# A change to a kernel

A Trainium2 kernel in Tile for eight cores. Each change is traced through the code before it is run; then its result is given, and at the end why.

## The inputs

From the reference program:

~~~python
kernel_name = 'mk_perceiver_d1_seqx_r4_5e67eb'
~~~

The reference program's inputs, by name, type and shape, before any split over the cores:

~~~text
x: bfloat16 [1, 128, 256]
ctx_1024: bfloat16 [1, 12544, 256]
L0_xattn_Wq: bfloat16 [256, 1024]
L0_xattn_Wk: bfloat16 [256, 1024]
L0_xattn_Wv: bfloat16 [256, 1024]
L0_xattn_Wo: bfloat16 [1024, 256]
L0_attn_W_qkv: bfloat16 [768, 256]
L0_attn_proj: bfloat16 [16, 16, 128]
L0_attn_W_out: bfloat16 [256, 256]
L0_attn_b_out: bfloat16 [256]
L0_ffn_gate_w: bfloat16 [16, 256]
L0_ffn_w1: bfloat16 [16, 256, 1024]
L0_ffn_w2: bfloat16 [16, 1024, 256]
~~~

## The kernel

This version passes the check below. Parts that the changes do not touch are left out, as marked.

~~~python
import concourse.bass as bass
from concourse import mybir
BF = mybir.dt.bfloat16
F32 = mybir.dt.float32
ALU = mybir.AluOpType
ACT = mybir.ActivationFunctionType
ENG = mybir.EngineType
MESH = ("core_a", "core_b", "hbm")
GROUPS = [list(range(8))]
NT = 12
E1 = 65
# ... lines 12 to 19 stand in the diff
    }
def kernel(tc, ins, outs):
    nc = tc.nc
    x_d = ins["x"]
    ctx_d = ins["ctx_1024"]
    out_d = outs[0]
    pid = nc.partition_id()
# ... lines 27 to 49 stand in the diff
        lneps = cp.tile([128, 1], F32, name="lneps")
        nc.vector.memset(lneps[:], -18.420680743952367)
        warm = cp.tile([128, 512], BF, name="warm")
# ... lines 53 to 56 left out
        n2 = cp.tile([128, NT + 1], F32, name="n2")
        sc = cp.tile([128, NT + 1], F32, name="sc")
        qn_all = cp.tile([128, 8, 1], F32, name="qn_all")
        fl_all = cp.tile([128, 8, 1], F32, name="fl_all")
        flag = cp.tile([1, 1], mybir.dt.int32, name="flag")
        ident = cp.tile([128, 128], BF, name="ident")
# ... lines 63 to 70 stand in the diff
        wqk16 = cp.tile([16, 4, 256], BF, name="wqk16")
        wvg = cp.tile([48, 256], BF, name="wvg")
        proj_sb = cp.tile([16, 2, 128], BF, name="proj_sb")
# ... lines 74 to 76 left out
        wo_sb = cp.tile([128, 8, 256], BF, name="wo_sb")
# ... lines 78 to 83 left out
        slot = cp.tile([128, 16, 32], F32, name="slot")
        slotT = cp.tile([64, 8], F32, name="slotT")
        slot_own = cp.tile([128, 2, 10], F32, name="slot_own")
# ... lines 87 to 92 stand in the diff
            for s in range(2):
                nc.sync.dma_start(out=wqk16[:, 2 * s:2 * s + 2, :],
                                  in_=wqkv[bass.ds(pid * 32 + 256 * s, 32), :].rearrange("(h j) d -> j h d", j=16))
            nc.sync.dma_start(out=wvg[0:32, :], in_=wqkv[bass.ds(pid * 32 + 512, 32), :])
            nc.sync.dma_start(out=wvg[32:48, :], in_=ins["L0_ffn_gate_w"][:, :])
            nc.sync.dma_start(out=proj_sb[:], in_=ins["L0_attn_proj"].rearrange("h j f -> j h f"))
# ... lines 99 to 109 stand in the diff
                                    fill=0.0, base=0, channel_multiplier=-1)
            nc.gpsimd.iota(iota_e[:], pattern=[[1, 16]], base=0, channel_multiplier=0)
# ... lines 112 to 116 left out
            nc.gpsimd.tensor_copy(out=slot_own[:], in_=slot[:, bass.ds(pid * 2, 2), 0:10])
# ... lines 118 to 122 left out
        def rstd_of(src, name, st=None):
            if st is None:
                st = wp.tile([128, 6], F32, name=name + "_st", tag=name + "_st")
                nc.vector.bn_stats(out=st[:], in_=src)
# ... lines 127 to 129 left out
            nc.scalar.activation(out=lnv[:], in_=mv[:, 1:2], func=ACT.Ln, bias=eps[:])
            rstd = wp.tile([128, 1], F32, name=name + "_rs", tag=name + "_rs")
# ... lines 132 to 138 stand in the diff
        wgT = cp.tile([128, 2, 16], BF, name="wgT")
        bg = cp.tile([1, 16], BF, name="bg")
        recv = [wp.tile([128, 8, E1], BF, name=f"recv{h}") for h in range(2)]
        part = [wp.tile([128, 8, E1], BF, name=f"part{h}") for h in range(2)]
# ... lines 143 to 145 left out
        def exchange(dst, src, **kw):
            with tc.collective(replica_groups=GROUPS, shared_outs=[dst], sems=1) as cc:
                inc = cc.remote_dma_broadcast_einops(dst, src, remote_sem=cc.sems[0], **kw)
                cc.wait_inc(cc.sems[0], inc, acquire=[dst])
        with tc.psum_pool(name="pa", bufs=1) as pa, tc.manual_schedule(engines={ENG.PE, ENG.DVE, ENG.Activation, ENG.Pool, ENG.SP}):
            with tc.psum_pool(name="ps", bufs=1) as ps:
                def dummy(n):
                    wps = pa.tile([128, 512], F32, name="wps", tag="u", bufs=2)
                    for _ in range(n):
                        nc.tensor.matmul(wps[:], lhsT=warm[:, 0:128], rhs=warm[:], start=True, stop=True)
                def ctx_transpose(t0, n, act=False, tag="u"):
                    ct_ps = pa.tile([128, 2, 512], BF, name="ct_ps", tag=tag, bufs=2 if tag == "u" else 1)
                    for j in range(n):
                        for c in range(2):
                            nc.tensor.transpose(ct_ps[:, c, 128 * j:128 * j + 128], ctx_sb[:, t0 + j, 128 * c:128 * c + 128], ident[:])
                    if act:
# ... lines 162 to 197 stand in the diff
                        nc.scalar.activation(out=nsq[:], in_=ctx_sb[:, t, :], func=ACT.Square, accum_out=n2[:, t:t + 1])
                ok = wp.tile([128, NT + 1], F32, name="ok")
                qm2 = wp.tile([128, 1], F32, name="qm2")
                def scales(t0, t1):
                    nc.vector.tensor_scalar(out=ok[:, t0:t1], in0=n2[:, t0:t1], scalar1=qm2[:], scalar2=SAFE, op0=ALU.mult, op1=ALU.is_lt)
                    nc.vector.tensor_scalar(out=sc[:, t0:t1], in0=ok[:, t0:t1], scalar1=0.125, scalar2=None, op0=ALU.mult)
# ... lines 204 to 259 stand in the diff
                scales(0, 4)
                wqc = wp.tile([16, 4, 256], BF, name="wqc")
# ... lines 262 to 264 left out
                def prep0():
                    nc.vector.tensor_reduce(out=sm[:, 4:5], in_=wvg[:], axis=mybir.AxisListType.X, op=ALU.add)
                    for i in range(4):
                        nc.vector.tensor_reduce(out=sm[0:16, i:i + 1], in_=wqk16[:, i, :], axis=mybir.AxisListType.X, op=ALU.add)
                    nc.vector.tensor_scalar(out=wc[0:16, 0:4], in0=sm[0:16, 0:4], scalar1=1.0 / 256, scalar2=None, op0=ALU.mult)
                    nc.vector.tensor_scalar(out=wc[:, 4:5], in0=sm[:, 4:5], scalar1=1.0 / 256, scalar2=None, op0=ALU.mult)
                    for i in range(4):
                        nc.gpsimd.tensor_scalar(out=wqc[:, i, :], in0=wqk16[:, i, :], scalar1=wc[0:16, i:i + 1], scalar2=None, op0=ALU.subtract)
# ... lines 273 to 310 stand in the diff
                    return px
                def extra_av(px):
# ... lines 313 to 338 stand in the diff
                        nc.tensor.transpose(ot_ps[:], o_sb[:].rearrange("p h d -> p (h d)"), ident[:])
                    nc.vector.tensor_copy(out=oT[w, :], in_=ot_ps[w, :])
                    exchange(oT_all[w], oT[w, :], repeat="R p f -> S p R f")
                def flush(h, acc):
                    for b in range(2):
                        dst = part[h][:, 4 * b:4 * b + 4, :]
                        src = acc[b][:].rearrange("p (r e) -> p r e", r=4)
                        if h == 0:
                            nc.vector.tensor_tensor(out=dst, in0=src, in1=xfull[:, 0, 4 * b:4 * b + 4, :], op=ALU.add)
                        elif b == 0:
                            nc.vector.tensor_copy(out=dst, in_=src)
                        else:
# ... lines 351 to 400 stand in the diff
                warming = [True]
                def dummy(n, w=512):
                    for _ in range(n if warming[0] else 0):
                        nc.tensor.matmul(d_ps[:, 0:w], lhsT=warm[:, 0:128], rhs=warm[:, 0:w], start=True, stop=True)
                def project():
                    for r in range(8):
                        y_mm(oT_all[:, r, :], wo_sb[:, r, :], stop=r == 7)
                y_ps = pa.tile([128, 256], F32, name="y_ps", tag="acc1")
                def y_mm(lhsT, rhs, start=False, stop=False):
                    nc.tensor.matmul(y_ps[:], lhsT=lhsT, rhs=rhs, start=start, stop=stop, skip_group_check=True)
                def prep1(s):
# ... lines 412 to 417 left out
                    nc.scalar.copy(out=wall[:, :, o:o + 256], in_=wf_ps[:].rearrange("p c h f -> p c (h f)"))
                def prep2():
                    wt_ps = pt.tile([128, 2, 512], BF, name="wt_ps", tag="lg")
                    for c in range(2):
                        nc.tensor.transpose(wt_ps[:, c, 0:48], wvc[:, 128 * c:128 * c + 128], ident[0:48, 0:48])
                        for k in range(2):
                            nc.tensor.transpose(wt_ps[:, c, 128 + 128 * k:256 + 128 * k], wout_sb[:, k, 128 * c:128 * c + 128], ident[:])
                    nc.scalar.copy(out=wall[:, :, 256:288], in_=wt_ps[:, :, 0:32])
                    nc.scalar.copy(out=gateT[:], in_=wt_ps[:, :, 32:48])
                    nc.scalar.copy(out=woutT[:], in_=wt_ps[:, :, 128:384])
                def prep3():
# ... lines 429 to 435 left out
                    nc.scalar.copy(out=wgT[:], in_=wg_ps[:, 0:2, :])
                    nc.scalar.copy(out=bg[:], in_=wg_ps[0:1, 2, :])
                def finish_layers():
                    xb = wp.tile([128, 256], BF, name="xb", tag="xb")
                    nc.vector.tensor_copy(out=xb[:], in_=y_ps[:])
                    t1_ps = pa.tile([128, 2, 128], BF, name="t1_ps", tag="acc0")
                    for c in range(2):
                        nc.tensor.transpose(t1_ps[:, c, :], xb[:, 128 * c:128 * c + 128], ident[:])
# ... lines 444 to 446 left out
                    nc.scalar.activation(out=ez[:], in_=lnv1[:], func=ACT.Exp, scale=0.5, bias=lneps[:])
# ... lines 448 to 451 left out
                    q_ps = pt.tile([128, 256], F32, name="q_ps", tag="q")
                    for c in range(2):
                        nc.tensor.matmul(q_ps[:], lhsT=xbT[:, c, :], rhs=wall[:, c, 288:544], start=c == 0, stop=c == 1)
                    k_ps = pt.tile([128, 288], F32, name="k_ps", tag="k")
                    for c in range(2):
                        nc.tensor.matmul(k_ps[:], lhsT=xbT[:, c, :], rhs=wall[:, c, 0:288], start=c == 0, stop=c == 1)
                    lg_ps = pt.tile([128, 16], F32, name="lg_ps", tag="lg")
                    for c in range(2):
                        nc.tensor.matmul(lg_ps[:], lhsT=xbT[:, c, :], rhs=gateT[:, c, :], start=c == 0, stop=False, skip_group_check=True)
                    nc.tensor.matmul(lg_ps[:], lhsT=ones_row[:], rhs=bg[:], start=False, stop=False, skip_group_check=True)
# ... lines 462 to 469 left out
                    nc.vector.tensor_scalar(out=qm[:], in0=q_ps[:], scalar1=0.0, scalar2=None, op0=ALU.min)
                    nc.vector.tensor_scalar(out=km[:], in0=k_ps[:, 0:256], scalar1=0.0, scalar2=None, op0=ALU.min)
                    nc.scalar.activation(out=qe[:], in_=qm[:], func=ACT.Exp, scale=rs1[:], bias=hb[:])
                    nc.scalar.activation(out=ke[:], in_=km[:], func=ACT.Exp, scale=rs1[:], bias=hb[:])
                    nc.vector.tensor_scalar(out=v1[:, :, 0:16], in0=k_ps[:, 256:288].rearrange("p (h d) -> p h d", h=2), scalar1=rs1[:],
                                            scalar2=rs1[:], op0=ALU.mult, op1=ALU.mult)
                    nc.vector.scalar_tensor_tensor(out=qp[:], in0=q_ps[:], scalar=0.0, in1=qe[:], op0=ALU.max, op1=ALU.add)
                    nc.vector.scalar_tensor_tensor(out=kp[:], in0=k_ps[:, 0:256], scalar=0.0, in1=ke[:], op0=ALU.max, op1=ALU.add)
                    nc.gpsimd.tensor_copy(out=v1[:, :, 16:17], in_=rs1[:].unsqueeze(1).to_broadcast([128, 2, 1]))
                    qpt_ps = pa.tile([128, 2, 128], BF, name="qpt_ps", tag="u", bufs=2)
                    for h in range(2):
                        nc.tensor.transpose(qpt_ps[:, h, :], qp[:, 128 * h:128 * h + 128], ident[:])
                    kv_ps = pa.tile([128, 2, 17], F32, name="kv_ps", tag="acc0")
# ... lines 483 to 488 left out
                    nc.scalar.copy(out=kv[:], in_=kv_ps[:])
                    a_ps = pa.tile([128, 2, 17], F32, name="a_ps", tag="u", bufs=2)
# ... lines 491 to 498 left out
                    nc.vector.tensor_tensor(out=a_sb[:], in0=a_ps[:, :, 0:16], in1=rz[:].unsqueeze(2).to_broadcast([128, 2, 16]), op=ALU.mult)
                    a_all = wp.tile([128, 8, 32], BF, name="a_all", tag="a_all")
                    exchange(a_all[:], a_sb[:].rearrange("p h d -> p (h d)"), repeat="R p f -> S p R f")
                    at_ps = pa.tile([128, 2, 128], BF, name="at_ps", tag="acc0")
                    for c in range(2):
                        nc.tensor.transpose(at_ps[:, c, :], a_all[:, 4 * c:4 * c + 4, :].rearrange("p r d -> p (r d)"), ident[:])
# ... lines 505 to 507 left out
                    for c in range(2):
                        nc.tensor.matmul(lg_ps[:], lhsT=aT[:, c, :], rhs=wgT[:, c, :], start=False, stop=c == 1, skip_group_check=True)
# ... lines 510 to 516 left out
                    nc.scalar.copy(out=lg[:], in_=lg_ps[:])
# ... lines 518 to 520 left out
                    nc.vector.tensor_tensor(out=mask[:], in0=iota_e[:], in1=ix8[:, 0:1].to_broadcast([128, 16]), op=ALU.is_equal)
                    mv3, rs3, _ = rstd_of(None, "ln3", st3)
                    rk_ps = pa.tile([128, 16], F32, name="rk_ps", tag="u", bufs=2)
# ... lines 524 to 535 left out
                    dp_ps = pa.tile([128, 2, 20], F32, name="dp_ps", tag="acc0")
# ... lines 537 to 554 left out
                    nc.vector.tensor_scalar(out=pdiag[:, 0, :], in0=ident[:], scalar1=pe128[:], scalar2=None, op0=ALU.mult)
                    nc.vector.tensor_scalar(out=pdiag[:, 1, :], in0=ident[:], scalar1=prk[:], scalar2=None, op0=ALU.mult)
# ... lines 557 to 559 left out
                    eo_ps = [pa.tile([128, 256], F32, name="eo_ps", tag="u", bufs=2) for e in range(2)]
# ... lines 561 to 571 left out
                    nc.vector.tensor_tensor(out=dT[:], in0=pt_ps[:].unsqueeze(1).to_broadcast([64, 8, 128]),
                                            in1=slotT[:].unsqueeze(2).to_broadcast([64, 8, 128]), op=ALU.is_equal)
                    nc.vector.tensor_copy(out=eo[0:10, :], in_=eo_ps[0][0:10, :])
                    nc.scalar.copy(out=eo[32:42, :], in_=eo_ps[1][32:42, :])
                    nc.scalar.activation(out=le[:], in_=lg[:], func=ACT.Exp, bias=nmx[:], scale=rs3[:], accum_out=lsum[:])
                    wgt = wp.tile([128, 1], F32, name="wgt", tag="wgt")
                    nc.vector.reciprocal(out=wgt[:], in_=lsum[:])
                    with tc.collective(replica_groups=GROUPS, shared_outs=[eo_all[:]], sems=1) as cc:
                        inc = 0
                        for e in range(2):
                            inc += cc.remote_dma_broadcast_einops(eo_all[32 * e:32 * e + 10], eo[32 * e:32 * e + 10, :],
                                                                  remote_sem=cc.sems[0], repeat="R p f -> S p R f")
                        cc.wait_inc(cc.sems[0], inc, acquire=[eo_all[:]])
# ... lines 585 to 591 left out
                merge(1)
                y_mm(ident[:], x_sb[:], start=True)
                prep2()
                head_out(1)
# ... lines 596 to 602 left out
                finish_layers()
                unsafe = nc.values_load(flag[:], min_val=0, max_val=1)
# ... lines 605 to 611 stand in the diff
                    nc.vector.memset(oacc[:], 0.0)
                    with tc.For_i(0, 98, 1) as it:
                        cx = wp.tile([128, 256], BF, name="cx")
                        nc.sync.dma_start(out=cx[:], in_=ctx_d[0, bass.ds(it * 128, 128), :])
                        cxt_ps = pa.tile([128, 2, 128], BF, name="cxt_ps", tag="acc0")
                        for c in range(2):
                            nc.tensor.transpose(cxt_ps[:, c, :], cx[:, 128 * c:128 * c + 128], ident[:])
# ... lines 619 to 621 left out
                        for c in range(2):
                            nc.tensor.matmul(ve_ps[:], lhsT=cxT[:, c, :], rhs=wvo[:, c, :], start=c == 0, stop=c == 1)
                        ve = wp.tile([128, 2, E1], BF, name="ve")
                        nc.vector.memset(ve[:, :, 64:65], 1.0)
                        nc.vector.tensor_copy(out=ve[:, :, 0:64], in_=ve_ps[:].rearrange("p (h d) -> p h d", h=2))
                        for h in range(2):
                            se_ps = pt.tile([128, 128], F32, name="se_ps", tag="q")
                            for c in range(2):
                                nc.tensor.matmul(se_ps[:], lhsT=qt_own[:, h, c, :], rhs=cxT[:, c, :], start=c == 0, stop=c == 1)
                            tm = wp.tile([128, 1], F32, name="tm", tag="tm")
                            nc.vector.tensor_reduce(out=tm[:], in_=se_ps[:], axis=mybir.AxisListType.X, op=ALU.max)
# ... lines 633 to 636 left out
                            nc.scalar.activation(out=fix[:], in_=rmax[:, h:h + 1], func=ACT.Exp, bias=nm[:])
                            nc.vector.tensor_scalar(out=rmax[:, h:h + 1], in0=nm[:], scalar1=-1.0, scalar2=None, op0=ALU.mult)
                            pe = wp.tile([128, 128], BF, name="pe", tag="pe")
                            nc.scalar.activation(out=pe[:], in_=se_ps[:], func=ACT.Exp, scale=0.125, bias=nm[:])
                            pet_ps = pa.tile([128, 128], BF, name="pet_ps", tag="u", bufs=2)
                            nc.tensor.transpose(pet_ps[:], pe[:], ident[:])
                            peT = wp.tile([128, 128], BF, name="peT", tag="peT")
                            nc.vector.tensor_copy(out=peT[:], in_=pet_ps[:])
                            oe_ps = pa.tile([128, E1], F32, name="oe_ps", tag="u", bufs=2)
                            nc.tensor.matmul(oe_ps[:], lhsT=peT[:], rhs=ve[:, h, :], start=True, stop=True)
                            nc.vector.scalar_tensor_tensor(out=oacc[:, h, :], in0=oacc[:, h, :], scalar=fix[:], in1=oe_ps[:], op0=ALU.mult, op1=ALU.add)
                    for h in range(2):
                        normalise(h, oacc[:, h, :])
                        head_out(h)
                    y_mm(ident[:], x_sb[:], start=True)
                    project()
                    finish_layers()
~~~

## The check

Each version is built for the chip and then run in the instruction-level simulator with its race detector on. The run must end, and the outputs must be finite and agree with the reference within bounds. A version can fail by a data race, a semaphore race, a deadlock, NaN or inf, wrong values, a read of memory that it has not written, or a refusal by the build. The simulator fills memory that was never written with NaN and refuses most reads of bytes that still belong to an earlier tile. Tile gives a tile its slot at its first write; tiles of one tag take their slots in the order in which the code first writes them, while other ready work may be reordered; a deadlock over slots is found when the kernel is built.

## Change 1, to the kernel above

~~~diff
--- before.py
+++ after.py
@@ -12,8 +12,6 @@
 SAFE = (70.0 / 0.125) ** 2
 def input_shard_spec():
     return {
-        "L0_xattn_Wq": (None, MESH),
-        "L0_xattn_Wk": (None, MESH),
         "L0_attn_proj": (MESH, None, None),
         "L0_ffn_w1": (MESH, None, None),
         "L0_ffn_w2": (MESH, None, None),
@@ -27,23 +25,26 @@
     with tc.sbuf_pool(name="const", bufs=1) as cp, tc.sbuf_pool(name="work", bufs=1) as wp:
         x_sb = cp.tile([128, 256], BF, name="x_sb")
         nc.scalar.dma_start(out=x_sb[:], in_=x_d[0])
-        wq_sb = cp.tile([128, 2, 128], BF, name="wq_sb")
-        nc.scalar.dma_start(out=wq_sb[:], in_=ins["L0_xattn_Wq"].rearrange("(c p) n -> p c n", p=128))
-        wk_sb = cp.tile([128, 2, 128], BF, name="wk_sb")
-        nc.scalar.dma_start(out=wk_sb[:], in_=ins["L0_xattn_Wk"].rearrange("(c p) n -> p c n", p=128))
+        wq_sb = cp.tile([128, 2, 2, 64], BF, name="wq_sb")
+        wq_src = ins["L0_xattn_Wq"].rearrange("(c p) (h n) -> p h c n", p=128, h=2)
+        for h in range(2):
+            nc.scalar.dma_start(out=wq_sb[:, h], in_=wq_src[:, h, :, bass.ds(pid * 64, 64)])
         ctx_sb = cp.tile([128, NT + 1, 256], BF, name="ctx_sb")
+        wk_sb = cp.tile([128, 2, 1024], BF, name="wk_sb")
         wv_sb = cp.tile([128, 2, 1024], BF, name="wv_sb")
+        wk_src = ins["L0_xattn_Wk"].rearrange("(c p) n -> p c n", p=128)
         wv_src = ins["L0_xattn_Wv"].rearrange("(c p) n -> p c n", p=128)
         def load_ctx(t, n, row):
             nc.sync.dma_start(out=ctx_sb[:, t:t + n, :],
                               in_=ctx_d[0, bass.ds(row, 128 * n), :].rearrange("(t p) d -> p t d", p=128))
-        load_ctx(0, 2, pid * 1536)
+        load_ctx(0, 4, pid * 1536)
+        for i in range(2):
+            nc.sync.dma_start(out=wk_sb[:, :, 512 * i:512 * i + 512], in_=wk_src[:, :, 512 * i:512 * i + 512])
         nc.sync.dma_start(out=wv_sb[:, :, 0:512], in_=wv_src[:, :, 0:512])
-        nc.sync.dma_start(out=wv_sb[:, :, 512:1024], in_=wv_src[:, :, 512:1024])
-        load_ctx(2, 2, pid * 1536 + 256)
         load_ctx(4, 4, pid * 1536 + 512)
         load_ctx(8, 4, pid * 1536 + 1024)
         load_ctx(12, 1, (pid // 4) * 128 + 12288)
+        nc.sync.dma_start(out=wv_sb[:, :, 512:1024], in_=wv_src[:, :, 512:1024])
         quad = pid % 4
         eps = cp.tile([128, 1], F32, name="eps")
         nc.vector.memset(eps[:], 1e-5)
@@ -63,8 +64,12 @@
         nc.gpsimd.memset(ident[:], 0.0)
         nc.gpsimd.affine_select(out=ident[:], in_=ident[:], pattern=[[-1, 128]], compare_op=ALU.not_equal,
                                 fill=1.0, base=0, channel_multiplier=1)
-        v_sb = cp.tile([128, NT, 16, E1], BF, name="v_sb")
-        nc.vector.memset(v_sb[:, :, :, 64:65], 1.0)
+        v_sb = cp.tile([128, NT, 2, 8, E1], BF, name="v_sb")
+        nc.vector.memset(v_sb[:, :, :, :, 64:65], 1.0)
+        kT = cp.tile([128, 2, 4, NT * 128], BF, name="kT")
+        q_x = cp.tile([128, 2, 256], BF, name="q_x")
+        wkx = cp.tile([128, 2, 2, 128], BF, name="wkx")
+        wvx = cp.tile([128, 2, 2, 128], BF, name="wvx")
         vx_sb = cp.tile([128, 4, E1], BF, name="vx_sb")
         nc.vector.memset(vx_sb[:, :, 64:65], 1.0)
         xfull = cp.tile([128, 2, 8, E1], BF, name="xfull")
@@ -87,6 +92,8 @@
         v1 = cp.tile([128, 2, 17], BF, name="v1")
         eo = cp.tile([64, 256], BF, name="eo")
         eo_all = cp.tile([64, 8, 256], BF, name="eo_all")
+        def own_cols(w, i, n):
+            return w[:].rearrange("p c (h f) -> p c h f", h=2)[:, :, :, bass.ds(i * n, n)]
         def late_loads(after):
             nc.gpsimd.tensor_copy(out=wqk16[0:1, 0, 0:1], in_=after)
             wqkv = ins["L0_attn_W_qkv"]
@@ -99,11 +106,19 @@
             nc.sync.dma_start(out=wout_sb[:], in_=ins["L0_attn_W_out"].rearrange("(c p) i -> p c i", p=128))
             nc.sync.dma_start(out=bout_sb[:], in_=ins["L0_attn_b_out"][:].unsqueeze(0))
             nc.sync.dma_start(out=boutT[:], in_=ins["L0_attn_b_out"][:].rearrange("(c p one) -> p c one", p=128, one=1))
-            nc.sync.dma_start(out=wo_sb[:], in_=ins["L0_xattn_Wo"].rearrange("(r p) n -> p r n", p=128))
+            for h in range(2):
+                nc.sync.dma_start(out=wo_sb[64 * h:64 * h + 64], in_=ins["L0_xattn_Wo"][512 * h:512 * h + 512, :].rearrange("(r p) n -> p r n", p=64))
             for e in range(2):
                 nc.sync.dma_start(out=w1_sb[:, e], in_=ins["L0_ffn_w1"][e].rearrange("(c p) f -> p c f", p=128))
                 nc.sync.dma_start(out=w2_sb[:, e], in_=ins["L0_ffn_w2"][e].rearrange("(c p) d -> p c d", p=128))
             nc.gpsimd.memset(xfull[:], 0.0)
+            nc.gpsimd.tensor_copy(out=wkx[:], in_=own_cols(wk_sb, quad, 128))
+            nc.gpsimd.tensor_copy(out=wvx[:], in_=own_cols(wv_sb, quad, 128))
+            nc.gpsimd.memset(q_x[:], 0.0)
+            for h in range(2):
+                for g in range(2):
+                    nc.gpsimd.tensor_copy(out=q_x[64 * g:64 * g + 64, h, 128 * g:128 * g + 128],
+                                          in_=q_all[h][64 * g:64 * g + 64, bass.ds(quad * 2 + g, 1), :].rearrange("p r l -> p (r l)"))
         def late_constants():
             nc.gpsimd.memset(tri[:], 1.0)
             nc.gpsimd.affine_select(out=tri[:], in_=tri[:], pattern=[[1, 128]], compare_op=ALU.is_ge,
@@ -132,7 +147,7 @@
             nc.scalar.activation(out=rstd[:], in_=lnv[:], func=ACT.Exp, scale=-0.5)
             return mv, rstd, lnv
         ctxT = cp.tile([128, 2, (NT + 1) * 128], BF, name="ctxT")
-        qt_all = [cp.tile([128, 8, 2, 128], BF, name=f"qt_all{h}") for h in range(2)]
+        q_all = [cp.tile([128, 8, 128], BF, name=f"q_all{h}") for h in range(2)]
         wall = cp.tile([128, 2, 544], BF, name="wall")
         gateT = cp.tile([128, 2, 16], BF, name="gateT")
         woutT = cp.tile([128, 2, 256], BF, name="woutT")
@@ -162,36 +177,39 @@
                         nc.scalar.copy(out=ctxT[:, :, 128 * t0:128 * (t0 + n)], in_=ct_ps[:, :, 0:128 * n])
                     else:
                         nc.vector.tensor_copy(out=ctxT[:, :, 128 * t0:128 * (t0 + n)], in_=ct_ps[:, :, 0:128 * n])
-                def v_unit(t, hf, act):
-                    v_ps = pa.tile([128, 512], F32, name="v_ps", tag="u", bufs=2)
-                    for c in range(2):
-                        nc.tensor.matmul(v_ps[:], lhsT=ctxT[:, c, 128 * t:128 * t + 128],
-                                         rhs=wv_sb[:, c, 512 * hf:512 * hf + 512], start=c == 0, stop=c == 1)
-                    src = v_ps[:].rearrange("p (h d) -> p h d", h=8)
-                    dst = v_sb[:, t, 8 * hf:8 * hf + 8, 0:64]
+                def evacuate(dst, src, act):
                     if act:
                         nc.scalar.copy(out=dst, in_=src)
                     else:
                         nc.vector.tensor_copy(out=dst, in_=src)
-                units = [(t, hf) for t in range(NT) for hf in range(2)]
-                def next_units(*acts):
-                    for act in acts:
-                        if units:
-                            v_unit(*units.pop(0), act)
-                def v_tile(t, act):
-                    v_ps = ps.tile([128, 2, 512], F32, name="vt_ps", tag="S", bufs=2)
-                    for hf in range(2):
+                def k_cols(i, h):
+                    return lambda c: wk_sb[:, c, 512 * h + 128 * i:512 * h + 128 * i + 128]
+                def k_pair(i, h, g, act):
+                    k_ps = ps.tile([128, 2, 512], F32, name="kk_ps", tag="S", bufs=2)
+                    for j in range(2):
                         for c in range(2):
-                            nc.tensor.matmul(v_ps[:, hf, :], lhsT=ctxT[:, c, 128 * t:128 * t + 128],
-                                             rhs=wv_sb[:, c, 512 * hf:512 * hf + 512], start=c == 0, stop=c == 1)
-                    src = v_ps[:].rearrange("p f (h d) -> p (f h) d", h=8)
-                    dst = v_sb[:, t, :, 0:64]
-                    if act is None:
-                        return lambda: nc.vector.tensor_copy(out=dst, in_=src)
-                    if act:
-                        nc.scalar.copy(out=dst, in_=src)
-                    else:
-                        nc.vector.tensor_copy(out=dst, in_=src)
+                            nc.tensor.matmul(k_ps[:, j, :], lhsT=k_cols(i + j, h)(c), rhs=ctxT[:, c, 512 * g:512 * g + 512],
+                                             start=c == 0, stop=c == 1)
+                    evacuate(kT[:, h, i:i + 2, 512 * g:512 * g + 512], k_ps[:], act)
+                def k_unit(i, h, g, act):
+                    k_ps = pa.tile([128, 512], F32, name="k_ps", tag="u", bufs=2)
+                    for c in range(2):
+                        nc.tensor.matmul(k_ps[:], lhsT=k_cols(i, h)(c), rhs=ctxT[:, c, 512 * g:512 * g + 512], start=c == 0, stop=c == 1)
+                    evacuate(kT[:, h, i, 512 * g:512 * g + 512], k_ps[:], act)
+                def v_unit(t, h, act):
+                    v_ps = pa.tile([128, 512], F32, name="v_ps", tag="u", bufs=2)
+                    for c in range(2):
+                        nc.tensor.matmul(v_ps[:], lhsT=ctxT[:, c, 128 * t:128 * t + 128], rhs=wv_sb[:, c, 512 * h:512 * h + 512],
+                                         start=c == 0, stop=c == 1)
+                    evacuate(v_sb[:, t, h, :, 0:64], v_ps[:].rearrange("p (r d) -> p r d", r=8), act)
+                k_units = [(i, h, g) for h in range(2) for g in range(NT // 4) for i in range(4)][4:]
+                v_units = [(t, h) for h in range(2) for t in range(NT)]
+                def next_k(act=False):
+                    if k_units:
+                        k_unit(*k_units.pop(0), act)
+                def next_v(act=False):
+                    if v_units:
+                        v_unit(*v_units.pop(0), act)
                 def norms(t0, t1):
                     for t in range(t0, t1):
                         nsq = wp.tile([128, 256], BF, name="nsq", tag="nsq", bufs=2)
@@ -204,56 +222,62 @@
                 mv, rstd, _ = rstd_of(x_sb[:], "ln1")
                 xn = wp.tile([128, 256], BF, name="xn")
                 nc.vector.tensor_scalar(out=xn[:], in0=x_sb[:], scalar1=mv[:, 0:1], scalar2=rstd[:], op0=ALU.subtract, op1=ALU.mult)
+                wqd = wp.tile([128, 2, 2, 2, 64], BF, name="wqd")
+                nc.gpsimd.tensor_copy(out=wqd[:], in_=wq_sb[:].unsqueeze(3).to_broadcast([128, 2, 2, 2, 64]))
                 dummy(5)
                 tp = pa.tile([128, 2, 128], BF, name="tp", tag="acc0")
                 for c in range(2):
                     nc.tensor.transpose(tp[:, c, :], xn[:, 128 * c:128 * c + 128], ident[:])
                 xnT = wp.tile([128, 2, 128], BF, name="xnT")
                 nc.vector.tensor_copy(out=xnT[:], in_=tp[:])
+                ctx_transpose(0, 2, True)
+                q_ps = pa.tile([128, 2, 128], F32, name="q_ps", tag="acc0")
+                for h in range(2):
+                    for c in range(2):
+                        nc.tensor.matmul(q_ps[:, h, :], lhsT=wqd[:, h, c].rearrange("p two d -> p (two d)"),
+                                         rhs=xnT[:, c, :], start=c == 0, stop=c == 1)
+                q_own = wp.tile([128, 2, 128], BF, name="q_own")
+                nc.vector.tensor_copy(out=q_own[:], in_=q_ps[:])
+                ctx_transpose(2, 2, True)
+                k_pair(0, 0, 0, True)
+                wko = wp.tile([128, 2, 128], BF, name="wko")
+                nc.vector.tensor_copy(out=wko[:].rearrange("p c (h d) -> p c h d", h=2), in_=own_cols(wk_sb, pid, 64))
+                k_pair(2, 0, 0, False)
                 wkt_ps = pa.tile([128, 2, 128], BF, name="wkt_ps", tag="acc1")
                 for c in range(2):
-                    nc.tensor.transpose(wkt_ps[:, c, :], wk_sb[:, c, :], ident[:])
+                    nc.tensor.transpose(wkt_ps[:, c, :], wko[:, c, :], ident[:])
                 wkT = wp.tile([128, 2, 128], BF, name="wkT")
-                nc.scalar.copy(out=wkT[:], in_=wkt_ps[:])
-                ctx_transpose(0, 2, True)
-                q_ps = pa.tile([128, 128], F32, name="q_ps", tag="acc0")
-                for c in range(2):
-                    nc.tensor.matmul(q_ps[:], lhsT=wq_sb[:, c, :], rhs=xnT[:, c, :], start=c == 0, stop=c == 1)
-                qT = wp.tile([128, 128], BF, name="qT")
-                nc.vector.tensor_copy(out=qT[:], in_=q_ps[:])
+                nc.vector.tensor_copy(out=wkT[:], in_=wkt_ps[:])
+                norms(0, 4)
+                next_v(True)
                 qt_own = wp.tile([128, 2, 2, 128], BF, name="qt_own")
                 for h in range(2):
                     qt_ps = pa.tile([128, 2, 128], F32, name="qt_ps", tag=f"acc{h}")
                     for c in range(2):
                         nc.tensor.matmul(qt_ps[:, c, :], lhsT=wkT[64 * h:64 * h + 64, c, :],
-                                         rhs=qT[64 * h:64 * h + 64, :], start=True, stop=True)
+                                         rhs=q_own[64 * h:64 * h + 64, h, :], start=True, stop=True)
                     nc.vector.tensor_copy(out=qt_own[:, h], in_=qt_ps[:])
                 sq = wp.tile([128, 2, 2, 128], BF, name="sq")
                 nc.vector.tensor_tensor(out=sq[:], in0=qt_own[:], in1=qt_own[:], op=ALU.mult)
-                units = units[8:]
-                v_tile(0, True)
-                norms(0, 4)
-                ctx_transpose(2, 2)
-                evac1 = v_tile(1, None)
+                next_v(True)
+                next_v(True)
                 qn_ps = pa.tile([128, 2, 128], F32, name="qn_ps", tag="acc0")
                 for c in range(2):
                     nc.tensor.matmul(qn_ps[:], lhsT=ones[:], rhs=sq[:, :, c, :], start=c == 0, stop=c == 1)
                 qn = wp.tile([128, 1], F32, name="qn")
                 nc.vector.tensor_reduce(out=qn[:], in_=qn_ps[:].rearrange("p h l -> p (h l)"), axis=mybir.AxisListType.X, op=ALU.max)
-                evac1()
-                with tc.collective(replica_groups=GROUPS, shared_outs=[qt_all[0][:], qt_all[1][:], qn_all[:]], sems=3) as cc:
-                    incs = [cc.remote_dma_broadcast_einops(qt_all[h][:].rearrange("p r c l -> p r (c l)"),
-                                                           qt_own[:, h].rearrange("p c l -> p (c l)"),
-                                                           remote_sem=cc.sems[h], repeat="R p f -> S p R f") if h < 2 else
-                            cc.remote_dma_broadcast_einops(qn_all[:], qn[:], remote_sem=cc.sems[2], repeat="R p f -> S p R f")
-                            for h in (0, 2, 1)]
-                    for i, (h, t) in enumerate(zip((0, 2, 1), (qt_all[0], qn_all, qt_all[1]))):
-                        cc.wait_inc(cc.sems[h], incs[i], acquire=[t[:]])
-                late_loads(qt_all[1][0:1, 0, 0, 0:1])
+                next_v(True)
+                with tc.collective(replica_groups=GROUPS, shared_outs=[q_all[0][:], q_all[1][:], qn_all[:]], sems=3) as cc:
+                    incs = [cc.remote_dma_broadcast_einops(q_all[h][:], q_own[:, h, :], remote_sem=cc.sems[h], repeat="R p f -> S p R f")
+                            for h in range(2)]
+                    incs.append(cc.remote_dma_broadcast_einops(qn_all[:], qn[:], remote_sem=cc.sems[2], repeat="R p f -> S p R f"))
+                    for i, t in enumerate((q_all[0], q_all[1], qn_all)):
+                        cc.wait_inc(cc.sems[i], incs[i], acquire=[t[:]])
+                late_loads(q_all[1][0:1, 0, 0:1])
                 late_constants()
-                v_tile(2, True)
                 ctx_transpose(4, 4)
-                v_tile(3, False)
+                next_k(True)
+                next_k(False)
                 ctx_transpose(8, 4, tag="acc1")
                 ctx_transpose(12, 1, tag="acc0")
                 nc.vector.tensor_reduce(out=qm2[:], in_=qn_all[:].rearrange("p r f -> p (r f)"), axis=mybir.AxisListType.X, op=ALU.max)
@@ -273,38 +297,45 @@
                     nc.gpsimd.tensor_scalar(out=wvc[:], in0=wvg[:], scalar1=wc[:, 4:5], scalar2=None, op0=ALU.subtract)
                 def av(acc, t, h, p_sb):
                     for r in range(8):
-                        nc.tensor.matmul(acc[r // 4][:, (r % 4) * E1:(r % 4 + 1) * E1], lhsT=p_sb[:, 128 * r:128 * r + 128],
-                                         rhs=v_sb[:, t, 2 * r + h, :], start=(t == 0 and r % 4 == 0), stop=(t == NT - 1),
+                        o = 512 * (r % 2) + 128 * (r // 2)
+                        nc.tensor.matmul(acc[r // 4][:, (r % 4) * E1:(r % 4 + 1) * E1], lhsT=p_sb[:, o:o + 128],
+                                         rhs=v_sb[:, t, h, r, :], start=(t == 0 and r % 4 == 0), stop=(t == NT - 1),
                                          skip_group_check=True)
                 def score(t, h, split=False):
-                    p_sb = wp.tile([128, 1024], BF, name="p_sb", tag="p_sb", bufs=3)
+                    p_sb = wp.tile([128, 1024], BF, name="p_sb", tag="p_sb", bufs=5)
                     if split:
-                        s_ps = [pa.tile([128, 512], F32, name="sl_ps", tag=f"acc{j}") for j in range(2)]
+                        s_ps = [pa.tile([128, 512], F32, name="sl_ps", tag="u", bufs=2) for g in range(2)]
                         banks = [b[:] for b in s_ps]
                     else:
                         s_ps = ps.tile([128, 2, 512], F32, name="s_ps", tag="S", bufs=2)
-                        banks = [s_ps[:, j, :] for j in range(2)]
-                    for j in range(2):
-                        for c in range(2):
-                            nc.tensor.matmul(banks[j].rearrange("p (r l) -> p r l", r=4), lhsT=ctxT[:, c, 128 * t:128 * t + 128],
-                                             rhs=qt_all[h][:, 4 * j:4 * j + 4, c, :], start=c == 0, stop=c == 1)
+                        banks = [s_ps[:, g, :] for g in range(2)]
+                    for r in range(8):
+                        i, g = divmod(r, 2)
+                        nc.tensor.matmul(banks[g][:, 128 * i:128 * i + 128], lhsT=kT[64 * g:64 * g + 64, h, i, 128 * t:128 * t + 128],
+                                         rhs=q_all[h][64 * g:64 * g + 64, r, :], start=True, stop=True, skip_group_check=True)
                     if split:
-                        for j in range(2):
-                            nc.scalar.activation(out=p_sb[:, 512 * j:512 * j + 512], in_=banks[j], func=ACT.Exp, scale=sc[:, t:t + 1])
+                        for g in range(2):
+                            nc.scalar.activation(out=p_sb[:, 512 * g:512 * g + 512], in_=banks[g], func=ACT.Exp, scale=sc[:, t:t + 1])
                     else:
                         nc.scalar.activation(out=p_sb[:], in_=s_ps[:].rearrange("p a b -> p (a b)"), func=ACT.Exp, scale=sc[:, t:t + 1])
                     return p_sb
-                def extra_scores():
+                def extra_kv():
                     vx_ps = pa.tile([128, 256], F32, name="vx_ps", tag="u", bufs=2)
                     for c in range(2):
-                        nc.tensor.matmul(vx_ps[:], lhsT=ctxT[:, c, 128 * NT:128 * NT + 128], rhs=wv_sb[:, c, bass.ds(quad * 256, 256)],
+                        nc.tensor.matmul(vx_ps[:], lhsT=ctxT[:, c, 128 * NT:128 * NT + 128], rhs=wvx[:, c].rearrange("p h f -> p (h f)"),
                                          start=c == 0, stop=c == 1)
                     nc.vector.tensor_copy(out=vx_sb[:, :, 0:64], in_=vx_ps[:].rearrange("p (h d) -> p h d", h=4))
+                    kx_ps = pa.tile([128, 2, 128], F32, name="kx_ps", tag="u", bufs=2)
+                    for h in range(2):
+                        for c in range(2):
+                            nc.tensor.matmul(kx_ps[:, h, :], lhsT=wkx[:, c, h, :], rhs=ctxT[:, c, 128 * NT:128 * NT + 128], start=c == 0, stop=c == 1)
+                    kx = wp.tile([128, 2, 128], BF, name="kx")
+                    nc.vector.tensor_copy(out=kx[:], in_=kx_ps[:])
+                    return kx
+                def extra_scores(kx):
                     sx_ps = pa.tile([128, 2, 2, 128], F32, name="sx_ps", tag="u", bufs=2)
                     for h in range(2):
-                        for c in range(2):
-                            nc.tensor.matmul(sx_ps[:, h], lhsT=ctxT[:, c, 128 * NT:128 * NT + 128],
-                                             rhs=qt_all[h][:, bass.ds(quad * 2, 2), c, :], start=c == 0, stop=c == 1)
+                        nc.tensor.matmul(sx_ps[:, h], lhsT=kx[:, h, :], rhs=q_x[:, h, :], start=True, stop=True)
                     px = wp.tile([128, 2, 2, 128], BF, name="px")
                     nc.scalar.activation(out=px[:].rearrange("p h r l -> p (h r l)"), in_=sx_ps[:].rearrange("p h r l -> p (h r l)"), func=ACT.Exp,
                                          scale=sc[:, NT:NT + 1])
@@ -313,26 +344,26 @@
                     ax_ps = pa.tile([128, 2, 2, E1], F32, name="ax_ps", tag="u", bufs=2)
                     for h in range(2):
                         for r in range(2):
-                            nc.tensor.matmul(ax_ps[:, h, r, :], lhsT=px[:, h, r, :], rhs=vx_sb[:, 2 * r + h, :], start=True, stop=True)
+                            nc.tensor.matmul(ax_ps[:, h, r, :], lhsT=px[:, h, r, :], rhs=vx_sb[:, 2 * h + r, :], start=True, stop=True)
                     nc.vector.tensor_copy(out=xfull[:, :, bass.ds(quad * 2, 2), :], in_=ax_ps[:])
                 def normalise(h, o):
                     rden = wp.tile([128, 1], F32, name="rden", tag="rden", bufs=2)
                     nc.vector.reciprocal(out=rden[:], in_=o[:, 64:65])
                     nc.vector.tensor_scalar(out=o_sb[:, h, :], in0=o[:, 0:64], scalar1=rden[:], scalar2=None, op0=ALU.mult)
                 def merge(h):
-                    o_ps = pa.tile([128, E1], F32, name="o_ps", tag="acc0")
+                    o_ps = pa.tile([128, E1], F32, name="o_ps", tag="u", bufs=2)
                     for r in range(8):
                         nc.tensor.matmul(o_ps[:], lhsT=ident[:], rhs=recv[h][:, r, :], start=r == 0, stop=r == 7)
                     normalise(h, o_ps[:])
                 def safety_flag():
                     okr = wp.tile([128, 1], BF, name="okr")
                     nc.vector.tensor_reduce(out=okr[:], in_=fl_all[:].rearrange("p r f -> p (r f)"), axis=mybir.AxisListType.X, op=ALU.min)
-                    fl_ps = pa.tile([1, 1], F32, name="fl_ps", tag="acc0")
+                    fl_ps = pa.tile([1, 1], F32, name="fl_ps", tag="u", bufs=2)
                     nc.tensor.matmul(fl_ps[:], lhsT=okr[:], rhs=ones[:, 0:1], start=True, stop=True)
                     nc.vector.tensor_scalar(out=flag[:], in0=fl_ps[:], scalar1=127.5, scalar2=None, op0=ALU.is_lt)
                 def head_out(h):
                     w = slice(64 * h, 64 * h + 64)
-                    ot_ps = pa.tile([128, 128], BF, name="ot_ps", tag="acc0")
+                    ot_ps = pa.tile([128, 128], BF, name="ot_ps", tag="u", bufs=2)
                     if h == 0:
                         nc.tensor.transpose(ot_ps[0:64, :], o_sb[:, 0, :], ident[:])
                     else:
@@ -351,50 +382,50 @@
                             nc.scalar.copy(out=dst, in_=src)
                     exchange(recv[h][:], part[h][:], rearrange="R p S f -> S p R f")
                 accs = [[pa.tile([128, 4 * E1], F32, name=f"acc{b}", tag=f"acc{b}") for b in range(2)], None]
-                pend = None
-                for i in range(2 * NT):
-                    h, t = divmod(i, NT)
-                    p_sb = score(t, h, i == 2 * NT - 1)
-                    if h == 0:
-                        for t0, t1 in {0: [(4, 6)], 1: [(6, 7), (12, 13)], 2: [(7, 9)], 3: [(9, 11)], 4: [(11, 12)]}.get(t, []):
-                            norms(t0, t1)
-                        if t == 3:
-                            px = extra_scores()
-                        elif t == 5:
-                            extra_av(px)
-                            next_units(0)
-                        elif t == 9:
-                            next_units(0)
-                        else:
-                            next_units(0, 0)
-                        for t0, t1 in {1: [(4, 6)], 2: [(6, 7), (12, 13)], 3: [(7, 9)], 4: [(9, 11)], 5: [(11, 12)]}.get(t, []):
-                            scales(t0, t1)
-                        if t == 5:
-                            okm = wp.tile([128, 1], F32, name="okm")
-                            nc.vector.tensor_reduce(out=okm[:], in_=ok[:], axis=mybir.AxisListType.X, op=ALU.min)
-                            exchange(fl_all[:], okm[:], repeat="R p f -> S p R f")
-                    else:
-                        if t == 0:
-                            accs[1] = [pa.tile([128, 4 * E1], F32, name=f"accb{b}", tag="u", bufs=2) for b in range(2)]
-                        if t == 2:
-                            prep0()
-                        if t == 5:
-                            merge(0)
-                        if t == 6:
-                            head_out(0)
-                        if t == 8:
-                            safety_flag()
-                    if i == 2 * NT - 1:
+                pend = []
+                for i in range(NT):
+                    h, t = divmod(2 * i, NT)
+                    p_sb = [score(t, h), score(t + 1, h, i == NT - 1)]
+                    if i == NT // 2 + 1:
+                        accs[1] = [pa.tile([128, 4 * E1], F32, name=f"accb{b}", tag="acc%d" % b) for b in range(2)]
+                    if i == NT - 1:
                         for b in range(2):
                             nc.tensor.matmul(accs[1][b][:], lhsT=ident[:], rhs=xfull[:, 1, 4 * b:4 * b + 4, :].rearrange("p r e -> p (r e)"),
                                              start=False, stop=False, skip_group_check=True)
-                    if pend is not None:
-                        av(accs[pend[1]], *pend)
-                        if i == NT:
-                            flush(0, accs[0])
-                    pend = (t, h, p_sb)
-                assert not units
-                av(accs[1], *pend)
+                    for a in pend:
+                        av(accs[a[1]], *a)
+                    if i == NT // 2:
+                        flush(0, accs[0])
+                    pend = [(t, h, p_sb[0]), (t + 1, h, p_sb[1])]
+                    for t0, t1 in {0: [(4, 6)], 1: [(6, 8), (12, 13)], 2: [(8, 10)], 3: [(10, 12)]}.get(i, []):
+                        norms(t0, t1)
+                    if i == 3:
+                        kx = extra_kv()
+                    if i == 4:
+                        px = extra_scores(kx)
+                    if i == 5:
+                        extra_av(px)
+                    for n in range(2):
+                        next_v(i % 2 and n)
+                        if not 3 <= i <= 4 or n == 0:
+                            next_k()
+                    for t0, t1 in {0: [(4, 6)], 1: [(6, 8), (12, 13)], 2: [(8, 10)], 3: [(10, 12)]}.get(i, []):
+                        scales(t0, t1)
+                    if i == 3:
+                        okm = wp.tile([128, 1], F32, name="okm")
+                        nc.vector.tensor_reduce(out=okm[:], in_=ok[:], axis=mybir.AxisListType.X, op=ALU.min)
+                        exchange(fl_all[:], okm[:], repeat="R p f -> S p R f")
+                    if i == 7:
+                        prep0()
+                    if i == 8:
+                        merge(0)
+                    if i == 9:
+                        head_out(0)
+                    if i == 10:
+                        safety_flag()
+                assert not v_units and not k_units, (v_units, k_units)
+                for a in pend:
+                    av(accs[1], *a)
                 flush(1, accs[1])
             with tc.psum_pool(name="pt", bufs=1) as pt:
                 d_ps = pt.tile([128, 512], F32, name="d_ps")
@@ -605,7 +636,7 @@
                 with tc.If(unsafe > 0):
                     warming[0] = False
                     wvo = wp.tile([128, 2, 128], BF, name="wvo")
-                    nc.gpsimd.tensor_copy(out=wvo[:], in_=wv_sb[:, :, bass.ds(pid * 128, 128)])
+                    nc.gpsimd.tensor_copy(out=wvo[:].rearrange("p c (h d) -> p c h d", h=2), in_=own_cols(wv_sb, pid, 64))
                     rmax = wp.tile([128, 2], F32, name="rmax")
                     nc.vector.memset(rmax[:], -1e30)
                     oacc = wp.tile([128, 2, E1], F32, name="oacc")
~~~

### Trace

1. Hunks in order.
 - Shard spec: `L0_xattn_Wq` and `L0_xattn_Wk` lose their sharding.
 - Loads: `wq_sb` becomes [128,2,2,64], `wk_sb` [128,2,1024]; SP DMA order changes.
 - Constants: `v_sb` becomes [128,12,2,8,65]; new `kT`, `q_x`, `wkx`, `wvx`.
 - `own_cols`; `wo_sb` in two half loads; Pool copies added to `late_loads`.
 - `qt_all` becomes `q_all` [128,8,128] per head.
 - `k_pair` (tag S), `k_unit` and `v_unit` (tag u), two unit lists.
 - Prologue: `wqd`, `q_own`, `wko`; collective with three semaphores.
 - `av`, `score`, extras: new indices; split score moves to tag u; `p_sb` bufs 5.
 - `merge`, `safety_flag`, `head_out` move from acc0 to u.
 - Main loop: 12 trips of two scores; `accs[1]` moves to acc0/acc1.
 - Fallback `wvo` uses `own_cols`.

2. Head numbering. Do all operands name the same heads? `wq_src[:, h, :, bass.ds(pid * 64, 64)]` takes columns 512h+64·pid, so core r owns heads 8h+r. `own_cols(w, pid, 64)` gives the same for K and V. `k_cols(i, h)` takes 512h+128i, so partitions 64g..64g+63 of `kT[:, h, i]` are core r=2i+g. `v_unit` writes `v_sb[:, t, h, r, 0:64]` from column 512h+64r. `wo_sb[64h:64h+64]` takes rows 512h+64r+p, matching `oT_all` partition 64h+d of rank r. Consistent throughout.

3. Queries. `wqd` repeats 64 columns twice, so `q_ps[:, h, :]` holds the same q on partitions 0-63 and 64-127. A score with g=1 reads `q_all[h][64:128, r, :]`, a valid copy. `qt_own` takes `q_own[64h:64h+64, h, :]` against `wkT[64h:64h+64]`, also right. In `q_ps` the h=1 start clears bits of the bank only after h=0 has finished its two matmuls; by the Trainium skill's PSUM page data is untouched, so h=0 survives.

4. Operand ranks. The largest new patterns are the `v_sb` memset, free dims 12,2,8,1, and `wqd`, free dims 2,2,2,64. The SBUF page gives four step/count pairs beside a separate channel count, and adjacent dims here are mergeable. `sx_ps[:, h]` is [128,2,128] while `q_x[:, h, :]` is [128,256]: equal element counts and contiguous. Nothing printed forbids the differing rank; this remains a small build risk.

5. Row tiles. Can two row tiles write one PSUM bank? r=0: g=0, partitions 0-63, `banks[0][:, 0:128]`. r=1: g=1, partitions 64-127, `banks[1][:, 0:128]`. r=7: i=3, g=1, `banks[1][:, 384:512]`. Each row tile keeps its own bank in both S and split forms. The PSUM page makes different row tiles in one bank the hazard; the bank choice by g closes it. Repeated `start=True` clears bits only, and these columns never accumulate. `av` reads o=512(r%2)+128(r//2): r=3 gives 640, which is bank 1, i=1. Right.

6. K units. The list has 24 entries, minus the four for h=0,g=0 made by the two `k_pair` calls: 20. Before the loop (0,0,1),(1,0,1) run, after `ctx_transpose(4, 4)`. Trip 0: scores t=0,1 need g=0; then (2,0,1),(3,0,1). Trip 1 and 2 complete h=0,g=2. Trip 2 scores t=4,5 on finished g=1; trip 4 scores t=8,9 on finished g=2. Trips 3 and 4 pop one each: (0,1,0),(1,1,0); trip 5 pops (2,1,0),(3,1,0). Trip 6 is h=1,t=0: ready. Trips 6-7 finish g=1, used at trip 8; trips 8-9 finish g=2, used at trip 10. Count 2+6+2+10=20: the assertion holds.

7. V units. Four before the loop cover h=0,t=0..3 using the first `wv_sb` half. Trips 0-3 cover t=4..11; trips 4-9 cover h=1. Total 4+20=24. Trip 1 multiplies t=0,1; trip 3 multiplies t=4,5 (made in trip 0); trip 7 takes h=1,t=0,1 (made in trip 4). Each write precedes its read.

8. Scales. `scales(0, 4)` precedes the loop. Trip 0 makes 4-5, used in trip 2; trip 1 makes 6,7,12; trip 2 makes 8,9, used in trip 4; trip 3 makes 10,11, used in trip 5. Column 12 is used by `extra_scores` in trip 4. `okm` reduces after trip 3's scales, so all 13 columns are written.

9. Accumulators. Is `accs[1]` indexed while None? At trip 6 `pend` still holds h=0,t=10,11, so `accs[0]`; `flush(0, accs[0])` follows in that trip. Trip 7 creates `accs[1]`, first written by t=0,r=0 with start. The acc slots are freed by the flush, which depends on nothing later. The `xfull` matmul at trip 11 finds the bits set from t=0 and adds. `y_ps` (acc1) is first written after `flush(1)`. `merge`, `head_out` and `fl_ps` in u are read promptly.

10. Slots and banks. u 2 + acc0 + acc1 + S 2×2 = 8 banks, unchanged. `p_sb`: two pending plus two new is four live, with five slots. Split score takes both u slots at trip 11, after `fl_ps` of trip 10 is read; only ACT exps free them, and those precede any later u user. No cycle appears.

11. Extras. `wkx` and `wvx` copy from loads on SP; `q_x` is zeroed, then its diagonal blocks filled from `q_all` after the collective wait. `kx[64g+d]` meets `q_x[64g+d, h, 128g..]`, so column block g is core 2·quad+g. `vx_sb[:, 2h+r]` matches `wvx` order (h, r). `xfull` is zeroed by Pool, filled at trip 5, read at trip 6. Pool's wait on the late `wv_sb` half depends only on SP DMAs.

12. Collective. Each broadcast has its own semaphore, `incs[0..2]` pair with `(q_all[0], q_all[1], qn_all)` in order. `after` is [1,1] as before. The old split semaphores are all still waited.

13. Space. `kT` adds 24576 bytes, `wk_sb` 3584, `p_sb` 4096, the rest a few KiB, less 4096 from `q_all`; printed tiles remain far from 208 KiB.

14. Weighing. No ordering, index or slot fault follows from the printed lines. The riskiest new access is the two-row-tile score, closed by `banks[g]` paired with `kT[64 * g:64 * g + 64, ...]`. A small build risk remains from operand ranks. The forecast is that the version passes.

Verdict before the run: it passes the check (chance of passing: 77 in 100).

### Result

The version passed the check.

## Why change 1 passed

A near version was refused by the build:

~~~text
AssertionError: matmul: the stationary operand (lhsT) lowers to [[256, 128], [0, 2], [1, 64]], which must be a [K, M] pattern with exactly one free dimension (got 3 dims including the partition dim); slice or rearrange lhsT so its free dims merge (the compiler back end: "RHS AP can only have one free dimension")
~~~

From that version to this one (the hunks that bear on the fault; 8 others are left out):

~~~diff
--- before.py
+++ after.py
@@ -27,6 +26,8 @@
         x_sb = cp.tile([128, 256], BF, name="x_sb")
         nc.scalar.dma_start(out=x_sb[:], in_=x_d[0])
-        wq_sb = cp.tile([128, 2, 128], BF, name="wq_sb")
-        nc.scalar.dma_start(out=wq_sb[:], in_=ins["L0_xattn_Wq"].rearrange("(c p) n -> p c n", p=128))
+        wq_sb = cp.tile([128, 2, 2, 64], BF, name="wq_sb")
+        wq_src = ins["L0_xattn_Wq"].rearrange("(c p) (h n) -> p h c n", p=128, h=2)
+        for h in range(2):
+            nc.scalar.dma_start(out=wq_sb[:, h], in_=wq_src[:, h, :, bass.ds(pid * 64, 64)])
         ctx_sb = cp.tile([128, NT + 1, 256], BF, name="ctx_sb")
         wk_sb = cp.tile([128, 2, 1024], BF, name="wk_sb")
@@ -68,5 +69,6 @@
         kT = cp.tile([128, 2, 4, NT * 128], BF, name="kT")
         q_x = cp.tile([128, 2, 256], BF, name="q_x")
-        wkx = cp.tile([128, 2, 256], BF, name="wkx")
+        wkx = cp.tile([128, 2, 2, 128], BF, name="wkx")
+        wvx = cp.tile([128, 2, 2, 128], BF, name="wvx")
         vx_sb = cp.tile([128, 4, E1], BF, name="vx_sb")
         nc.vector.memset(vx_sb[:, :, 64:65], 1.0)
@@ -103,10 +107,12 @@
             nc.sync.dma_start(out=bout_sb[:], in_=ins["L0_attn_b_out"][:].unsqueeze(0))
             nc.sync.dma_start(out=boutT[:], in_=ins["L0_attn_b_out"][:].rearrange("(c p one) -> p c one", p=128, one=1))
-            nc.sync.dma_start(out=wo_sb[:], in_=ins["L0_xattn_Wo"].rearrange("(r p) n -> p r n", p=128))
+            for h in range(2):
+                nc.sync.dma_start(out=wo_sb[64 * h:64 * h + 64], in_=ins["L0_xattn_Wo"][512 * h:512 * h + 512, :].rearrange("(r p) n -> p r n", p=64))
             for e in range(2):
                 nc.sync.dma_start(out=w1_sb[:, e], in_=ins["L0_ffn_w1"][e].rearrange("(c p) f -> p c f", p=128))
                 nc.sync.dma_start(out=w2_sb[:, e], in_=ins["L0_ffn_w2"][e].rearrange("(c p) d -> p c d", p=128))
             nc.gpsimd.memset(xfull[:], 0.0)
-            nc.gpsimd.tensor_copy(out=wkx[:], in_=wk_sb[:, :, bass.ds(quad * 256, 256)])
+            nc.gpsimd.tensor_copy(out=wkx[:], in_=own_cols(wk_sb, quad, 128))
+            nc.gpsimd.tensor_copy(out=wvx[:], in_=own_cols(wv_sb, quad, 128))
             nc.gpsimd.memset(q_x[:], 0.0)
             for h in range(2):
@@ -178,5 +184,5 @@
                         nc.vector.tensor_copy(out=dst, in_=src)
                 def k_cols(i, h):
-                    return lambda c: wk_sb[:, c, 256 * i:256 * i + 256].rearrange("p (g f) -> p g f", g=2)[:, :, 64 * h:64 * h + 64]
+                    return lambda c: wk_sb[:, c, 512 * h + 128 * i:512 * h + 128 * i + 128]
                 def k_pair(i, h, g, act):
                     k_ps = ps.tile([128, 2, 512], F32, name="kk_ps", tag="S", bufs=2)
@@ -218,4 +223,6 @@
                 xn = wp.tile([128, 256], BF, name="xn")
                 nc.vector.tensor_scalar(out=xn[:], in0=x_sb[:], scalar1=mv[:, 0:1], scalar2=rstd[:], op0=ALU.subtract, op1=ALU.mult)
+                wqd = wp.tile([128, 2, 2, 2, 64], BF, name="wqd")
+                nc.gpsimd.tensor_copy(out=wqd[:], in_=wq_sb[:].unsqueeze(3).to_broadcast([128, 2, 2, 2, 64]))
                 dummy(5)
                 tp = pa.tile([128, 2, 128], BF, name="tp", tag="acc0")
@@ -228,5 +235,5 @@
                 for h in range(2):
                     for c in range(2):
-                        nc.tensor.matmul(q_ps[:, h, :], lhsT=wq_sb[:, c, 64 * h:64 * h + 64].unsqueeze(1).to_broadcast([128, 2, 64]),
+                        nc.tensor.matmul(q_ps[:, h, :], lhsT=wqd[:, h, c].rearrange("p two d -> p (two d)"),
                                          rhs=xnT[:, c, :], start=c == 0, stop=c == 1)
                 q_own = wp.tile([128, 2, 128], BF, name="q_own")
@@ -322,6 +329,5 @@
                     for h in range(2):
                         for c in range(2):
-                            w = wkx[:, c, :].rearrange("p (g f) -> p g f", g=2)[:, :, 64 * h:64 * h + 64]
-                            nc.tensor.matmul(kx_ps[:, h, :], lhsT=w, rhs=ctxT[:, c, 128 * NT:128 * NT + 128], start=c == 0, stop=c == 1)
+                            nc.tensor.matmul(kx_ps[:, h, :], lhsT=wkx[:, c, h, :], rhs=ctxT[:, c, 128 * NT:128 * NT + 128], start=c == 0, stop=c == 1)
                     kx = wp.tile([128, 2, 128], BF, name="kx")
                     nc.vector.tensor_copy(out=kx[:], in_=kx_ps[:])
~~~

The easiest place to break was the stationary operand of the q projection, which wants the same 64 columns twice. The near version passed `wq_sb[:, c, 64 * h:64 * h + 64].unsqueeze(1).to_broadcast([128, 2, 64])` as `lhsT`. With a row of 2·128 = 256 elements that lowers to `[[256, 128], [0, 2], [1, 64]]`, exactly the pattern in the message. The step-0 dim cannot merge with the 64, so two free dims remain and the build refuses.

The rule, one free dim for `lhsT`, comes from the message. Here Pool writes the repeat into `wqd`, and `wqd[:, h, c].rearrange("p two d -> p (two d)")` is 128 contiguous elements.

Two more stationary operands of the near version had the same shape of fault, not run because the build stopped first. Its `k_cols` gave two runs of 64 with a step of 128, and its `w` from `wkx` did likewise. The head order of columns, 512h+64r, makes `wk_sb[:, c, 512 * h + 128 * i:512 * h + 128 * i + 128]` and `wkx[:, c, h, :]` single runs of 128.

Row tiles are kept apart by `banks[g]` paired with `kT[64 * g:64 * g + 64, ...]`.

The trace in hindsight. Steps 2, 3 and 5 to 9 carried the forecast: head order, the doubled q, bank per row tile, and the unit and scale schedules; those counts (20 K units, 24 V units), and the 8 banks of step 10 and 24576 bytes for `kT` of step 13, recount correctly. The gap is in step 4: it weighed operand ranks for the `v_sb` memset, `wqd` and `sx_ps`, but never counted the free dims of each new `lhsT`, where the near version failed; step 3 took the doubling in `wqd` as a value question only. Step 13 spoke of the printed tiles only, and the left-out ones take space too. The result settles step 4's doubt about ranks, and step 13's question of space, for the build; the simulator pass leaves the chip's behaviour not run.

To carry over. When a change slices, repeats or reorders weights used as `lhsT`, lower each one to step and count pairs and check that its free dims merge into one; a step-0 repeat or a gap between head blocks does not merge.
